# A change to a kernel

A Trainium2 kernel in raw Bass. Each change is traced through the code before it is run; then its result is given, and at the end why.

## The inputs

From the reference program:

~~~python
kernel_name = 'mk_adaln_d1_jaxref_r4_d39cc9'
~~~

The reference program's inputs, by name, type and shape:

~~~text
L0_attn_x: float32 [1, 2048, 512]
L0_attn_Wqkv: float32 [512, 1536]
L0_attn_bqkv: float32 [1536]
L0_attn_Wout: float32 [512, 512]
L0_attn_bout: float32 [512]
L0_attn_slopes: float32 [16]
L0_ffn_gate_W_packed: int32 [4096, 256]
L0_ffn_gate_scales: float32 [4096, 16]
L0_ffn_up_W_packed: int32 [4096, 256]
L0_ffn_up_scales: float32 [4096, 16]
L0_ffn_down_W_packed: int32 [512, 2048]
L0_ffn_down_scales: float32 [512, 128]
L0_c: float32 [1, 512]
L0_wmod: float32 [512, 3072]
~~~

## The kernel

This version passes the check below. Parts that the changes do not touch are left out, as marked.

~~~python
from contextlib import ExitStack
import concourse.bass as bass
from concourse import mybir
F32 = mybir.dt.float32
F16 = mybir.dt.float16
I32 = mybir.dt.int32
ALU = mybir.AluOpType
ACT = mybir.ActivationFunctionType
P = 128
N = 2048
D = 512
KT = D // P
H = 16
HD = D // H
R = P // HD
C = P
NCH = N // C
GC = 4
G = NCH // GC
GT = GC * C
F = 4096
FC = 512
NF = F // FC
FT = FC // P
NT = N // GT
STEPS = NT * FT
UNITS = 12
EPS = 1e-5
W_SCALE = 2.0 ** 8
ATT_SCALE = 2.0 ** -4
MLP_SCALE = 2.0 ** -3
CODE_SCALE = 2.0 ** 14
CODE_MASK = 0x8E000000 - (1 << 32)
GELU_A = 0.7978845608028654
GELU_B = 0.044715
def adaln_block_kernel(nc, x, wmod, cond, wqkv, bqkv, bqk_cols, wout, bout, slopes, slopes_rg, codes, scales, out):
    with ExitStack() as ctx:
        def sb(name, shape, dt=F32):
            return ctx.enter_context(nc.sbuf_tensor(name, shape, dt))
        def sem(name):
            return ctx.enter_context(nc.semaphore(name))
# ... lines 42 to 53 left out
        vv = qkv[:, 4096:6144].rearrange("p (c n) -> p c n", c=GC)
# ... lines 55 to 62 left out
        pk = stage[:, 0:3072].bitcast(I32).rearrange("p (t m n) -> p t m n", t=2, m=3)
        scl = [stage[:, 3072:4608].rearrange("p (m n) -> p m n", m=3),
               h1[:, 0:3072].bitcast(F32).rearrange("p (m n) -> p m n", m=3)]
        wf = sb("wf", [P, 2, D])
        mask = sb("mask", [P, R * KT * C])
        mask_r = mask[:, :].rearrange("p (r n) -> p r n", r=R)
        pr = sb("pr", [P, R * KT * C])
        pr_r = pr[:, :].rearrange("p (r n) -> p r n", r=R)
        pr_rg = pr[:, :].rearrange("p (r g i) -> p r g i", r=R, g=KT)
        colsum = [wf[:, j, :] for j in range(2)]
        gt = [pr[:, 2 * D:3 * D], pr[:, 3 * D:4 * D]]
        T = [mask[:, j * D:(j + 1) * D] for j in range(2)]
        zhl = pr[:, 0:2 * D].bitcast(F16).rearrange("p (b s n) -> p b s n", b=2, s=2)
        qdec = sb("qdec", [P, KT * C])
        kdec = sb("kdec", [P, H])
        sdiag = sb("sdiag", [P, D])
        kd = sb("kd", [P, D])
        qd = sb("qd", [P, KT * C])
        S = sb("S", [P, 2, D])
        ga_bc = sb("ga_bc", [P, D])
        att_hl = sb("att_hl", [P, 2, D], F16)
        ht1 = [sb(f"ht1_{c}", [P, D])[:, :] for c in range(GC)]
        ht2 = [sb(f"ht2_{odd}", [P, D])[:, :] for odd in range(2)]
        ht = [ht1, ht2]
        xint = sb("xint", [P, D], I32)
        gb_bc = sb("gb_bc", [P, D])
        bga = sb("bga", [P, D])
        bv_bc = sb("bv_bc", [P, D])
        ident = sb("ident", [P, P])
        ones = sb("ones", [P, P])
        dif = kd[:, 0:P].bitcast(I32)
        difc = gt[0][:, 0:P]
        ge = gt[0][:, P:2 * P]
# ... lines 96 to 99 left out
        nsp = small[:, 20:24]
        bdec = small[:, 24:28]
        bqk = small[:, 28:36]
        nsl = small[:, 36:52]
# ... lines 104 to 113 left out
        ve = small[:, 62:63]
        rs = small[:, 63:64]
        slp = small[:, 76:92]
        tick, tick_x = small[:, 92:93], small[:, 93:94]
        ints = sb("ints", [P, 1], I32)
        mcol = sb("mcol", [P, 2, 2, KT])
        idxi = xint[:, 0:P]
        B = [ctx.enter_context(nc.psum_tensor(f"bank{b}", [P, 512], F32)) for b in range(8)]
        in_small, in_wmod0, in_wmod1, in_x0, in_x1, in_x, in_wout = (
            sem(n) for n in ("in_small", "in_wmod0", "in_wmod1", "in_x0", "in_x1", "in_x", "in_wout"))
        in_cond, in_rows = sem("in_cond"), sem("in_rows")
        in_wmod = [in_wmod0, in_wmod1]
        in_wq = [sem(f"in_wq{j}") for j in range(3)]
        in_half = [sem("in_half0"), sem("in_half1")]
        out_done = sem("out_done")
        iota_done, const_done, exp_done, mask_done, sdiag_done = (
            sem(n) for n in ("iota_done", "const_done", "exp_done", "mask_done", "sdiag_done"))
        silu_exp, silu_done, colsum_done, mod_mm, mod_row, gates_done = (
            sem(n) for n in ("silu_exp", "silu_done", "colsum_done", "mod_mm", "mod_row", "gates_done"))
        col_mm, col_done = sem("col_mm"), sem("col_done")
        wq_hi, wq_lo, wo_f, wo_hi, wo_lo = (sem(n) for n in ("wq_hi", "wq_lo", "wo_f", "wo_hi", "wo_lo"))
        dve_chain, pool_chain = sem("dve_chain"), sem("pool_chain")
        stats4_done, rstd4_done, norm1_done = (sem(n) for n in ("stats4_done", "rstd4_done", "norm1_done"))
        stats2_done, rstd2_done, norm2_done = (sem(n) for n in ("stats2_done", "rstd2_done", "norm2_done"))
        lt_done = [sem("lt1_done"), sem("lt2_done")]
        hm_done = [sem("hm1_done"), sem("hm2_done")]
        hhi_done = [sem("h1hi_done"), sem("h2hi_done")]
        hlo_done = [sem("h1lo_done"), sem("h2lo_done")]
        xb_done, x1_done = sem("xb_done"), sem("x1_done")
        qk_mm, qk_done, v_mm, v_done = (sem(n) for n in ("qk_mm", "qk_done", "v_mm", "v_done"))
        kt_mm, kd_done, sc_mm, pr_done = (sem(n) for n in ("kt_mm", "kd_done", "sc_mm", "pr_done"))
        st_mm, S_done, qd_done = (sem(n) for n in ("st_mm", "S_done", "qd_done"))
        av_mm, ahi_done, alo_done, wo_mm = (sem(n) for n in ("av_mm", "ahi_done", "alo_done", "wo_mm"))
        wf_done, whi_done, wlo_done = (sem(n) for n in ("wf_done", "whi_done", "wlo_done"))
        gate_mm, up_mm, dn_mm = (sem(n) for n in ("gate_mm", "up_mm", "dn_mm"))
        sq_done, u_done, th_done, w_done, z_done, zhi_done, zlo_done, acc_done = (
            sem(n) for n in ("sq_done", "u_done", "th_done", "w_done", "z_done", "zhi_done", "zlo_done", "acc_done"))
        block = ctx.enter_context(nc.Block())
        def wait(eng, s_, v_):
            if not (isinstance(v_, int) and v_ <= 0):
                eng.wait_ge(s_, v_)
        def xrow(n):
            return xs[:, bass.ds(n * D, D)]
        MODS = ["sa", "ca", "ga", "sb", "cb", "gb"]
        PIECES = ["sa", "ca", "ga", "gb", "sb", "cb"]
        def chunk0_unit(U):
            return ffw[0][:, U // 6, U // 3 % 2, :, U % 3, :]
        def chunk0_slot(c):
            return range(4 + 2 * c, 6 + 2 * c) if c > 0 else ()
        @block.sync
        def _(sp):
            sp.dma_start(cT, cond).then_inc(in_cond, 16)
            wm = wmod.rearrange("(k p) (s n) -> p k s n", p=P, s=6)
            def load_wmod(j):
                if j > 1:
                    sp.wait_ge(colsum_done, j - 1)
                sp.dma_start(wm_in[j % 2], wm[:, :, MODS.index(PIECES[j]), :]).then_inc(in_wmod[j % 2], 16)
            xv = x.rearrange("(g c p) n -> g p c n", p=P, c=GC)
            wqv = wqkv.rearrange("(k p) (j n) -> j p k n", p=P, j=3)
            def load_x(g, landed):
                sp.dma_start(xs[:, g * GC * D:(g + 1) * GC * D].rearrange("p (c n) -> p c n", c=GC),
                             xv[g]).then_inc(landed, 16)
            def load_wq(j):
                sp.dma_start(wq_in[j], wqv[j]).then_inc(in_wq[j], 16)
# ... lines 178 to 181 left out
            for r in range(R):
                sp.dma_start(spart[HD * r:HD * r + HD, :],
                             slopes_rg[r:r + 1, :].to_broadcast([HD, KT])).then_inc(in_small, 16)
            row = slopes.rearrange("(a n) -> a n", a=1)
            sp.dma_start(slp, row.to_broadcast([P, H])).then_inc(in_small, 16)
# ... lines 187 to 200 left out
            def load_half(c, t):
                sp.dma_start(pk[:, t, :, :], codes[bass.ds(c, 1), t].rearrange("a p m n -> (a p) m n")).then_inc(in_half[t], 16)
                src = scales[bass.ds(c, 1), t].rearrange("a b m n -> (a b) (m n)").unsqueeze(1)
                sp.dma_start(scl[t].rearrange("p m n -> p (m n)"),
                             src.to_broadcast([8, 16, 3 * D])).then_inc(in_half[t], 16)
# ... lines 206 to 219 left out
        def _(pool):
            nc.gpsimd.iota(dif, pattern=[[1, P]], base=0, channel_multiplier=-1).then_inc(iota_done, 1)
            nc.gpsimd.iota(idxi, pattern=[[1, P]], base=0, channel_multiplier=0).then_inc(iota_done, 1)
            nc.gpsimd.iota(ints[:, :], pattern=[[1, 1]], base=C, channel_multiplier=-1).then_inc(iota_done, 1)
            nc.gpsimd.memset(epow4, -0.5)
            nc.gpsimd.memset(epsc4, EPS).then_inc(pool_chain, 1)
            chain = [1]
            def ln1_rstd(g, base):
                pool.wait_ge(stats4_done, g + 1)
                nc.gpsimd.tensor_tensor(ve4, mv4.rearrange("p (c two) -> p two c", two=2)[:, 1, :], epsc4,
                                        ALU.add).then_inc(pool_chain, 1)
                pool.wait_ge(pool_chain, base + 1)
                nc.gpsimd.tensor_tensor(rs4, ve4, epow4, ALU.pow).then_inc(rstd4_done, 1)
            def ln2_rstd(n, base):
                pool.wait_ge(stats2_done, n + 1)
                nc.gpsimd.tensor_tensor(ve, mv[:, 1:2], epsc, ALU.add).then_inc(pool_chain, 1)
                pool.wait_ge(pool_chain, base + 1)
                nc.gpsimd.tensor_tensor(rs, ve, epow, ALU.pow).then_inc(rstd2_done, 1)
            def add_bias(m):
                nc.gpsimd.tensor_tensor(xrow(m), xrow(m), bga[:, :], ALU.add).then_inc(xb_done, 1)
            def decayed_q(n, c):
                wait(pool, av_mm, n)
                nc.gpsimd.tensor_tensor(qd[:, :].rearrange("p (g i) -> p g i", g=KT), qT[:, :, c * C:(c + 1) * C],
                                        qdec[:, :].rearrange("p (g i) -> p g i", g=KT), ALU.mult).then_inc(qd_done, 1)
            def group(g, base, first=False, last=False):
                k = 0
                if not first:
                    ln2_rstd(g * GC - 1, base)
                    k += 1
                if not last:
                    ln1_rstd(g + 1, base + k)
                    k += 1
                if not last:
                    for c in range(GC):
                        pool.wait_ge(norm1_done, (g * GC + GC) + (c + 1))
                        add_bias((g + 1) * GC + c)
                pool.wait_ge(qk_done, g * 8 + 4)
                for c in range(GC):
                    decayed_q(g * GC + c, c)
                    if c > 0:
                        ln2_rstd(g * GC + c - 1, base + k)
                        k += 1
                return k
            pool.wait_ge(pool_chain, 1)
            ln1_rstd(0, chain[0])
            chain[0] += 1
            pool.wait_ge(gates_done, 2)
            for m in range(GC):
                add_bias(m)
            pool.wait_ge(exp_done, 6)
            chain[0] += group(0, chain[0], first=True)
            per = 1 + GC
            base = chain[0]
            with pool.Fori(1, G - 1) as g:
                assert group(g, (g - 1) * per + base) == per
            base += (G - 2) * per
            base += group(G - 1, base, last=True)
            ln2_rstd(NCH - 1, base)
        @block.scalar
        def _(act):
            act.wait_ge(in_cond, 16)
            nc.scalar.activation(ce, cT, ACT.Exp, scale=-1.0).then_inc(silu_exp, 1)
            def mod_rows(j):
                act.wait_ge(mod_mm, j + 1)
                nc.scalar.copy((ga_bc, gb_bc)[j][:, :], B[6 + j][:, :]).then_inc(mod_row, 1)
            def modulate(ln, m, i, col):
                act.wait_ge(lt_done[ln], m + 1)
                h = ht[ln][i]
                for k in range(KT):
                    cols = slice(k * C, (k + 1) * C)
                    ins = nc.scalar.activation(h[:, cols], B[(5, 7)[ln]][:, cols], ACT.Identity,
                                               bias=mcol[:, ln, 0, k:k + 1], scale=mcol[:, ln, 1, k:k + 1])
                ins.then_inc(hm_done[ln], 1)
                act.wait_ge(hm_done[ln], m + 1)
                dstT = h1_hl[:, 0, :, col:col + C] if ln == 0 else h2hi[:, :, bass.ds(col, C)]
                nc.scalar.copy(dstT, h.rearrange("p (k t) -> p k t", k=KT)).then_inc(hhi_done[ln], 1)
            def wqkv_hi(j):
                act.wait_ge(in_wq[j], 16)
                for k in range(KT):
                    nc.scalar.activation(wqkv_hl[:, j, 0, k, :], wq_in[j][:, k, :], ACT.Copy,
                                         scale=W_SCALE).then_inc(wq_hi, 1)
            def mask_exp(r):
                for g in range(KT):
                    h = R * g + r
                    nc.scalar.activation(mask_r[:, r, g * C:(g + 1) * C], difc, ACT.Exp,
                                         scale=nsl[:, h:h + 1]).then_inc(exp_done, 1)
            wqkv_hi(0)
            act.wait_ge(col_done, 1)
            for k in range(KT):
                act.wait_ge(lt_done[0], k + 1)
                nc.scalar.activation(ht1[k], B[k][:, :], ACT.Identity, bias=mcol[:, 0, 0, k:k + 1],
                                     scale=mcol[:, 0, 1, k:k + 1]).then_inc(hm_done[0], 1)
                act.wait_ge(hm_done[0], k + 1)
                nc.scalar.copy(h1_hl[:, 0, k, :], ht1[k]).then_inc(hhi_done[0], 1)
            wqkv_hi(1)
            act.wait_ge(const_done, 1)
            def beside_qk(i):
                if i == 0:
                    wqkv_hi(2)
                elif i == 1:
                    nc.scalar.activation(bdec, nsp, ACT.Exp, scale=float(C)).then_inc(exp_done, 1)
                    nc.scalar.activation(kdec[:, :], nsl, ACT.Exp, scale=cj).then_inc(exp_done, 1)
                    for g in range(KT):
                        nc.scalar.activation(qdec[:, g * C:(g + 1) * C], idx, ACT.Exp, scale=nsp[:, g:g + 1]).then_inc(exp_done, 1)
                    mask_exp(0)
                elif i == 2:
# ... lines 326 to 331 left out
            def att_hi(n):
                act.wait_ge(av_mm, n + 1)
                nc.scalar.activation(att_hl[:, 0, :], B[6][:, :], ACT.Copy, scale=ATT_SCALE).then_inc(ahi_done, 1)
            def qk_out(g, i):
                act.wait_ge(qk_mm, g * 8 + i + 1)
                dstT = (qT, kT)[i // KT][:, i % KT, :]
                nc.scalar.activation(dstT, B[i % 4][:, :], ACT.Identity, bias=bqk[:, i:i + 1],
                                     scale=1.0 / W_SCALE).then_inc(qk_done, 1)
            def weight_hi(U, dstW):
                act.wait_ge(wf_done, U + 1)
                nc.scalar.copy(dstW[:, 0], wf[:, U % 2, :]).then_inc(whi_done, 1)
            def group(g, first=False, last=False):
                for i in range(8):
                    qk_out(g, i)
                    if first:
                        beside_qk(i)
                    else:
                        if i == 0:
                            modulate(1, g * GC - 2, 0, (g * GC - 2) * C)
                        if i == 5:
                            modulate(1, g * GC - 1, 1, (g * GC - 1) * C)
                    if last and i == 4:
                        act.wait_ge(qk_mm, NCH * 2 - 4)
                        for U in range(3):
                            weight_hi(U, chunk0_unit(U))
                if first:
                    for k in range(KT):
                        act.wait_ge(wo_f, k + 1)
                        nc.scalar.copy(wo_hl[:, 0, k, :], wo_in[:, k, :]).then_inc(wo_hi, 1)
                if last:
                    act.wait_ge(qk_mm, NCH * 2)
                    for U in range(3, 6):
                        weight_hi(U, chunk0_unit(U))
                for c in range(GC):
                    n = g * GC + c
                    units = chunk0_slot(c) if last else ()
                    if last:
                        act.wait_ge(v_mm, NCH)
                    for U in units:
                        weight_hi(U, chunk0_unit(U))
                    if not (last and c == GC - 1):
                        act.wait_ge(st_mm, n + 1)
                        nc.scalar.copy(S[:, (c + 1) % 2, :], B[5][:, :]).then_inc(S_done, 1)
                    att_hi(n)
                    if not last:
                        modulate(0, n + GC, c, c * C)
                    if c > 1:
                        if first and c == 2:
                            act.wait_ge(col_done, 2)
                        modulate(1, n - 2, c % 2, (n - 2) * C)
            group(0, first=True)
            with act.Fori(1, G - 1) as g:
                group(g)
            group(G - 1, last=True)
            def chunk(c, par, first=False, last=False):
                for t in range(NT):
                    for ft in range(FT):
                        s = c * STEPS + (t * FT + ft)
                        b = ft % 2
                        act.wait_ge(gate_mm, s + 1)
                        if not (first and t == 0 and ft < 2):
                            act.wait_ge(zlo_done, s - 1)
                        nc.scalar.activation(T[b], B[b][:, :], ACT.Square, scale=1.0 / W_SCALE).then_inc(sq_done, 1)
                        if first and t == 0 and ft == 0:
                            modulate(1, NCH - 2, 0, (NCH - 2) * C)
                        act.wait_ge(u_done, s + 1)
                        nc.scalar.activation(T[b], T[b], ACT.Tanh, scale=GELU_A * GELU_B / W_SCALE).then_inc(th_done, 1)
                        if ft > 0 and not last:
                            th, nib, m = t // 2, t % 2, ft - 1
                            i = 3 * t + m
                            act.wait_ge(wf_done, c * UNITS + (UNITS + i + 1))
                            wait(act, dn_mm, c * (STEPS * GC))
                            nc.scalar.copy(ffw[1 - par][:, th, nib, 0, m, :], wf[:, i % 2, :]).then_inc(whi_done, 1)
                        act.wait_ge(z_done, s + 1)
                        if not (first and t == 0 and ft < 2):
                            act.wait_ge(dn_mm, c * (STEPS * GC) + GC * (t * FT + ft - 1))
                        nc.scalar.copy(zhl[:, b, 0, :], T[b]).then_inc(zhi_done, 1)
                        if first and t == 0 and ft == 0:
                            modulate(1, NCH - 1, 1, (NCH - 1) * C)
            chunk(0, 0, first=True)
            with act.Fori(0, (NF - 2) // 2) as cp:
                chunk(cp * 2 + 1, 1)
                chunk(cp * 2 + 2, 0)
            chunk(NF - 1, 1, last=True)
        @block.vector
        def _(dve):
            links = [0]
            def link(ins, base, k):
                ins.then_inc(dve_chain, 1)
                dve.wait_ge(dve_chain, base + k)
            def link0(ins):
                links[0] += 1
                link(ins, links[0], 0)
            V = nc.vector
            V.memset(ones[:, :], 1.0)
            V.memset(S[:, 0, :], 0.0).then_inc(S_done, 1)
            dve.wait_ge(iota_done, 3)
            V.tensor_scalar(ident[:, :], dif, 0.0, None, ALU.is_equal)
            V.tensor_scalar(difc, dif, 0.0, None, ALU.max)
            V.tensor_scalar(ge, dif, 0.0, None, ALU.is_ge)
            V.tensor_copy(idx, idxi)
            V.tensor_copy(cj, ints[:, :])
            dve.wait_ge(in_cond, 16)
            dve.wait_ge(silu_exp, 1)
            link0(V.tensor_scalar(c1, ce, 1.0, None, ALU.add))
            link0(V.reciprocal(ce, c1))
            V.tensor_tensor(sil, cT, ce, ALU.mult).then_inc(silu_done, 1)
            def mod_sum(j, base):
                dve.wait_ge(in_wmod[j % 2], 16 * (j // 2 + 1))
                if j > 1:
                    dve.wait_ge(*((col_mm, j - 1) if j < 4 else (mod_mm, j - 3)))
                w, t = wm_in[j % 2], colsum[j % 2]
                link(V.tensor_scalar(t, w[:, 0, :], sil[:, 0:1], None, ALU.mult), base, 1)
                for k in range(1, KT):
                    ins = V.scalar_tensor_tensor(t, w[:, k, :], sil[:, k:k + 1], t, ALU.mult, ALU.add)
                    if k < KT - 1:
                        link(ins, base, k + 1)
                ins.then_inc(colsum_done, 1)
                return KT - 1
            def columns(ln):
                dve.wait_ge(col_mm, 2 * ln + 2)
                bank = B[(5, 7)[ln]]
                V.tensor_copy(mcol[:, ln, 0, :], bank[:, 0:KT])
                V.tensor_scalar(mcol[:, ln, 1, :], bank[:, KT:2 * KT], 1.0, None, ALU.add).then_inc(col_done, 1)
            def ln1(g, base, k):
                for c in range(GC):
                    ins = V.bn_stats(stat4[:, 6 * c:6 * c + 6], xrow(g * GC + c))
                ins.then_inc(dve_chain, 1)
                dve.wait_ge(dve_chain, base + k)
                V.memset(tick, 0.0)
                for c in range(GC):
                    ins = V.bn_aggr(mv4[:, 2 * c:2 * c + 2], stat4[:, 6 * c:6 * c + 6])
                ins.then_inc(stats4_done, 1)
            def ln1_normalise(g, c):
                return V.tensor_scalar(ht1[c], xrow(g * GC + c), mv4[:, 2 * c:2 * c + 1], rs4[:, c:c + 1],
                                       ALU.subtract, ALU.mult)
            def ln2_normalise(n, odd):
                dve.wait_ge(rstd2_done, n + 1)
                V.tensor_scalar(ht2[odd], xrow(n), mv[:, 0:1], rs, ALU.subtract, ALU.mult).then_inc(norm2_done, 1)
            def split_lo(ln, m, i, col):
                dve.wait_ge(hhi_done[ln], m + 1)
                hi, lo = ((h1_hl[:, j, :, col:col + C] for j in range(2)) if ln == 0 else
                          (h[:, :, bass.ds(col, C)] for h in (h2hi, h2lo)))
                V.tensor_tensor(lo, ht[ln][i].rearrange("p (k t) -> p k t", k=KT), hi,
                                ALU.subtract).then_inc(hlo_done[ln], 1)
            def wq_split(j, tiles=range(KT)):
                for k in tiles:
                    dve.wait_ge(wq_hi, j * KT + k + 1)
                    V.scalar_tensor_tensor(wqkv_hl[:, j, 1, k, :], wq_in[j][:, k, :], W_SCALE,
                                           wqkv_hl[:, j, 0, k, :], ALU.mult, ALU.subtract).then_inc(wq_lo, 1)
            dve.wait_ge(in_x0, 16)
            links[0] += 1
# ... lines 484 to 493 left out
            for k in range(KT):
                dve.wait_ge(hhi_done[0], k + 1)
                V.tensor_tensor(h1_hl[:, 1, k, :], ht1[k], h1_hl[:, 0, k, :], ALU.subtract).then_inc(hlo_done[0], 1)
            dve.wait_ge(in_small, 16 * 6)
            V.tensor_scalar(nsp, spart, -1.0, None, ALU.mult)
            V.tensor_scalar(nsl, slp, -1.0, None, ALU.mult).then_inc(const_done, 1)
            wq_split(1)
            wq_split(2)
            links[0] += mod_sum(2, links[0])
            links[0] += mod_sum(3, links[0])
            dve.wait_ge(exp_done, 6 + R * KT)
            for r in range(R):
                m3 = mask_r[:, r, :].rearrange("p (g i) -> p g i", g=KT)
                V.tensor_tensor(m3, m3, ge.unsqueeze(1).to_broadcast([P, KT, C]), ALU.mult).then_inc(mask_done, 1)
            for g in range(KT):
                ins = V.tensor_scalar(sdiag[:, g * C:(g + 1) * C], ident[:, :], bdec[:, g:g + 1], None, ALU.mult)
            ins.then_inc(sdiag_done, 1)
            def guard(g_bc):
                V.tensor_scalar(gt[0], g_bc[:, :], 0.0, 2.0, ALU.is_ge, ALU.mult)
                link0(V.scalar_tensor_tensor(gt[1], g_bc[:, :], -1.0, g_bc[:, :], ALU.mult, ALU.max))
                link0(V.tensor_scalar(gt[1], gt[1], 0.25, None, ALU.max))
                return V.scalar_tensor_tensor(g_bc[:, :], gt[0], -1.0, gt[1], ALU.add, ALU.mult)
            dve.wait_ge(mask_done, R)
            dve.wait_ge(in_rows, 32)
            dve.wait_ge(mod_row, 1)
            guard(ga_bc).then_inc(gates_done, 1)
            dve.wait_ge(gates_done, 1)
            V.tensor_tensor(bga[:, :], bga[:, :], ga_bc[:, :], ALU.mult).then_inc(gates_done, 1)
            dve.wait_ge(in_wout, 16)
            for k in range(KT):
                V.scalar_tensor_tensor(wo_in[:, k, :], wo_in[:, k, :], W_SCALE, ga_bc[:, :], ALU.mult,
                                       ALU.mult).then_inc(wo_f, 1)
            dve.wait_ge(mod_row, 2)
            guard(gb_bc).then_inc(gates_done, 1)
            dve.wait_ge(gates_done, 3)
            def att_lo(n):
                dve.wait_ge(ahi_done, n + 1)
                V.scalar_tensor_tensor(att_hl[:, 1, :], B[6][:, :], ATT_SCALE, att_hl[:, 0, :], ALU.mult,
                                       ALU.subtract).then_inc(alo_done, 1)
            def residual(n, k0, base):
                dve.wait_ge(wo_mm, n + 1)
                dve.wait_ge(xb_done, n + 1)
                V.scalar_tensor_tensor(xrow(n), B[4][:, :], 1.0 / (W_SCALE * ATT_SCALE), xrow(n), ALU.mult,
                                       ALU.add).then_inc(x1_done, 1)
                dve.wait_ge(x1_done, n + 1)
                V.memset(tick, 0.0)
                V.bn_stats(stat, xrow(n)).then_inc(dve_chain, 1)
                dve.wait_ge(dve_chain, base + k0)
                V.memset(tick, 0.0)
                V.bn_aggr(mv, stat).then_inc(stats2_done, 1)
            def v_out(g, c):
                dve.wait_ge(v_mm, g * GC + c + 1)
                V.scalar_tensor_tensor(vv[:, c, :], B[c][:, :], 1.0 / W_SCALE, bv_bc[:, :], ALU.mult,
                                       ALU.add).then_inc(v_done, 1)
            def decode(i, th, nib, m, k, base):
                codes_t = pk[:, th, m, :]
                sc_t = scl[th][:, m, :]
                if m == 2 and nib == 0:
                    V.tensor_tensor(sc_t, sc_t, gb_bc[:, :], ALU.mult)
                link(V.tensor_scalar(xint[:, :], codes_t, 28 - 4 * nib, 3, ALU.logical_shift_left,
                                     ALU.arith_shift_right), base, k + 1)
                link(V.tensor_scalar(xint[:, :], xint[:, :], CODE_MASK, None, ALU.bitwise_and), base, k + 2)
                val = xint[:, :].bitcast(F16).rearrange("p (n two) -> p n two", two=2)[:, :, 1]
                V.scalar_tensor_tensor(wf[:, i % 2, :], val, CODE_SCALE * W_SCALE, sc_t, ALU.mult,
                                       ALU.mult).then_inc(wf_done, 1)
                return 2
            def weight_lo(U, i, dstW):
                dve.wait_ge(whi_done, U + 1)
                V.tensor_tensor(dstW[:, 1], wf[:, i % 2, :], dstW[:, 0], ALU.subtract).then_inc(wlo_done, 1)
            def chunk0(U, k, base):
                wait(dve, wf_done, U)
                used = decode(U, U // 6, U // 3 % 2, U % 3, k, base)
                if U > 0:
                    weight_lo(U - 1, U - 1, chunk0_unit(U - 1))
                return used
            def decayed_k(n):
                dve.wait_ge(kt_mm, n + 1)
                V.tensor_tensor(kd[:, :].rearrange("p (h d) -> p h d", h=H),
                                B[4][:, :].rearrange("p (h d) -> p h d", h=H),
                                kdec[:, :].unsqueeze(2).to_broadcast([P, H, HD]), ALU.mult).then_inc(kd_done, 1)
            def slot(n, c, base, first, last):
                k = 0
                units = chunk0_slot(c) if last else ()
                if not (last and c == GC - 1):
                    decayed_k(n)
                if c > 1:
                    ln2_normalise(n - 2, c % 2)
                if c > 0 and not last:
                    split_lo(0, n + (GC - 1), c - 1, (c - 1) * C)
                if last and c == 1:
                    dve.wait_ge(in_half[1], 32)
                for U in units:
                    k += chunk0(U, k, base)
                for r in range(R):
                    dve.wait_ge(sc_mm, R * n + r + 1)
                    V.tensor_tensor(pr_r[:, r, :], B[r][:, :], mask_r[:, r, :], ALU.mult).then_inc(pr_done, 1)
                if last and c == GC - 1:
                    weight_lo(UNITS - 1, UNITS - 1, chunk0_unit(UNITS - 1))
                if c == GC - 1:
                    split_lo(1, n - 3, (c + 1) % 2, (n - 3) * C)
                if first and c == 0:
                    for kk in range(KT):
                        dve.wait_ge(wo_hi, kk + 1)
                        V.tensor_tensor(wo_hl[:, 1, kk, :], wo_in[:, kk, :], wo_hl[:, 0, kk, :],
                                        ALU.subtract).then_inc(wo_lo, 1)
                elif first and c < 3:
                    k += mod_sum(c + 3, base + k)
                if c > 0:
                    k += 1
                    residual(n - 1, k, base)
                att_lo(n)
                if first and c == 2:
                    columns(1)
                if c == GC - 1:
                    ln2_normalise(n - 1, (c + 1) % 2)
                    if not last:
                        split_lo(0, n + GC, c, c * C)
                    split_lo(1, n - 2, c % 2, (n - 2) * C)
                return k
            def group(g, base, first=False, last=False):
                k = 0
                p3 = g * GC - 1
                if not first:
                    k += 1
                    residual(p3, k, base)
                if not last:
                    dve.wait_ge(*((in_x1, 16) if first else (in_x, 32)))
                    V.memset(tick_x, 0.0)
                    k += 1
                    ln1(g + 1, base, k)
                    dve.wait_ge(rstd4_done, g + 2)
                    for c in range(GC):
                        ln1_normalise(g + 1, c).then_inc(norm1_done, 1)
                if not first:
                    ln2_normalise(p3, 1)
                    split_lo(1, p3 - 1, 0, (p3 - 1) * C)
                if last:
                    dve.wait_ge(in_half[0], 32)
                    for U in range(3):
                        k += chunk0(U, k, base)
                if not first:
                    split_lo(1, p3, 1, p3 * C)
                for c in range(GC):
                    if last and c < 3:
                        k += chunk0(3 + c, k, base)
                    v_out(g, c)
                for c in range(GC):
                    k += slot(g * GC + c, c, base + k, first, last)
                return k
# ... lines 643 to 652 left out
            def accumulate(tile_no, t):
                for q in range(GC):
                    n = t * GC + q
                    dve.wait_ge(dn_mm, tile_no * (FT * GC) + ((FT - 1) * GC + q + 1))
                    V.scalar_tensor_tensor(xs[:, n * D:(n + 1) * D], B[4 + q][:, :], 1.0 / (W_SCALE * MLP_SCALE),
                                           xs[:, n * D:(n + 1) * D], ALU.mult, ALU.add).then_inc(acc_done, 1)
            def chunk(c, par, base, first=False, last=False):
                k = 0
                for t in range(NT):
                    for ft in range(FT):
# ... lines 663 to 667 left out
                        dve.wait_ge(sq_done, s + 1)
                        V.scalar_tensor_tensor(T[b], T[b], 1.0 / GELU_B, B[b][:, :], ALU.add, ALU.mult).then_inc(u_done, 1)
                        if first and t == 0 and ft == 0:
                            ln2_normalise(NCH - 1, 1)
# ... lines 672 to 675 left out
                        dve.wait_ge(th_done, s + 1)
                        V.scalar_tensor_tensor(T[b], T[b], 1.0, B[b][:, :], ALU.add, ALU.mult).then_inc(w_done, 1)
                        dve.wait_ge(w_done, s + 1)
                        dve.wait_ge(up_mm, s + 1)
                        V.scalar_tensor_tensor(T[b], T[b], 0.5 * MLP_SCALE / (W_SCALE * W_SCALE), B[2 + b][:, :],
                                               ALU.mult, ALU.mult).then_inc(z_done, 1)
                        dve.wait_ge(zhi_done, s + 1)
                        V.tensor_tensor(zhl[:, b, 1, :], T[b], zhl[:, b, 0, :], ALU.subtract).then_inc(zlo_done, 1)
# ... lines 684 to 699 left out
        def _(pe):
            T_ = nc.tensor
            def mod_row_mm(j):
                pe.wait_ge(colsum_done, j + 3)
                T_.matmul(B[6 + j][:, :], ones[:, :], colsum[j], start=True, stop=True).then_inc(mod_mm, 1)
            def mod_columns(j, bank):
                pe.wait_ge(colsum_done, j + 1)
                for k in range(KT):
                    w = colsum[j % 2][:, k * P:(k + 1) * P]
                    if bank == 7:
                        w = colsum[j % 2].rearrange("p (j q two) -> p j two q", j=2, two=2)[:, k // 2, k % 2, :]
                    col = j % 2 * KT + k
                    ins = T_.matmul(B[bank][:, col:col + 1], w, ones[:, 0:1], start=True, stop=True)
                ins.then_inc(col_mm, 1)
            def transpose4(bank, src, landed):
                for k in range(KT):
                    ins = T_.transpose(B[bank][:, k * P:(k + 1) * P], src(k), ident[:, :])
                ins.then_inc(landed, 1)
            def ln1_transpose(c, bank):
                transpose4(bank, lambda k: ht1[c][:, k * P:(k + 1) * P], lt_done[0])
            def three(out_, whi, wlo, mhi, mlo, start, stop):
                T_.matmul(out_, whi, mhi, start=start, stop=False)
                T_.matmul(out_, whi, mlo, start=False, stop=False)
                return T_.matmul(out_, wlo, mhi, start=False, stop=stop)
            def qk_tile(g, i, first):
                b = i % 4
                if i >= 4:
                    pe.wait_ge(qk_done, g * 8 + i - 3)
                j, col = i // KT, i % KT * P
                for k in range(KT):
                    if first and i == 0:
                        pe.wait_ge(hhi_done[0], k + 1)
                        pe.wait_ge(hlo_done[0], k + 1)
                    ins = three(B[b][:, :], wqkv_hl[:, j, 0, k, col:col + P], wqkv_hl[:, j, 1, k, col:col + P],
                                h1_hl[:, 0, k, :], h1_hl[:, 1, k, :], k == 0, k == KT - 1)
                ins.then_inc(qk_mm, 1)
            def v_tile(g, c):
                pe.wait_ge(qk_done, g * 8 + 5 + c)
                for k in range(KT):
                    ins = three(B[c][:, :], h1_hl[:, 0, k, c * C:(c + 1) * C], h1_hl[:, 1, k, c * C:(c + 1) * C],
                                wqkv_hl[:, 2, 0, k, :], wqkv_hl[:, 2, 1, k, :], k == 0, k == KT - 1)
                ins.then_inc(v_mm, 1)
            def out_proj(n, tiles=range(KT)):
                pe.wait_ge(ahi_done, n + 1)
                pe.wait_ge(alo_done, n + 1)
                for k in tiles:
                    a = att_hl[:, :, k * P:(k + 1) * P]
                    ins = three(B[4][:, :], a[:, 0, :], a[:, 1, :], wo_hl[:, 0, k, :], wo_hl[:, 1, k, :], k == 0, k == KT - 1)
                if k == KT - 1:
                    ins.then_inc(wo_mm, 1)
            def ln2(m, odd):
                pe.wait_ge(norm2_done, m + 1)
                wait(pe, hm_done[1], m)
                h = ht2[odd].rearrange("p (j q two) -> p j two q", j=2, two=2)
                transpose4(7, lambda k: h[:, k // 2, k % 2, :], lt_done[1])
            mod_columns(0, 5)
            for c in range(GC):
                pe.wait_ge(norm1_done, c + 1)
                for k in range(KT):
                    ins = T_.transpose(B[k][:, c * C:(c + 1) * C], ht1[c][:, k * P:(k + 1) * P], ident[:, :])
                    if c == GC - 1:
                        ins.then_inc(lt_done[0], 1)
            mod_columns(1, 5)
            def transpose_k(g, c):
                if c == 0:
                    pe.wait_ge(qk_done, g * 8 + 8)
                    wait(pe, x1_done, g * GC)
                elif c > 1:
                    pe.wait_ge(x1_done, g * GC + (c - 1))
                else:
                    pe.wait_ge(kd_done, g * GC + c)
                transpose4(4, lambda k: kT[:, k, c * C:(c + 1) * C], kt_mm)
            def scores(n, c, tiles=range(KT)):
                for k in tiles:
                    for r in range(R):
                        if c == 0 and k == 0:
                            pe.wait_ge(v_done, n + r + 1)
                        rows = slice(HD * r, HD * r + HD)
                        ins = T_.matmul(B[r][:, k * C:(k + 1) * C], kT[rows, k, c * C:(c + 1) * C],
                                        qT[rows, k, c * C:(c + 1) * C], start=True, stop=True)
                        if k == KT - 1:
                            ins.then_inc(sc_mm, 1)
            def new_state(n, c, last):
                pe.wait_ge(kd_done, n + 1)
                if not (c > 0 and last):
                    pe.wait_ge(hm_done[0], n + GC)
                pe.wait_ge(S_done, n + 1)
                for k in range(KT):
                    cols = slice(k * P, (k + 1) * P)
                    T_.matmul(B[5][:, cols], sdiag[:, cols], S[:, c % 2, cols], start=(k == 0), stop=False,
                              skip_group_check=True)
                for k in range(KT):
                    for r in range(R):
                        h0 = (R * k + r) * HD
                        ins = T_.matmul(B[5][HD * r:HD * r + HD, h0:h0 + HD], kd[:, h0:h0 + HD],
                                        vv[:, c, h0:h0 + HD], start=False, stop=(k == KT - 1 and r == R - 1),
                                        skip_group_check=True)
                ins.then_inc(st_mm, 1)
            def slot(g, c, first, last):
                n = g * GC + c
                state = not (last and c == GC - 1)
                if state:
                    transpose_k(g, c)
                if first and c == 1:
                    pe.wait_ge(wo_lo, KT)
                if c == 0:
                    scores(n, c)
                else:
                    scores(n, c, range(0, 2))
                    if state:
                        pe.wait_ge(kd_done, n + 1)
                    else:
                        pe.wait_ge(x1_done, n - 1)
                    out_proj(n - 1, range(0, 2))
                    scores(n, c, range(2, KT))
                    out_proj(n - 1, range(2, KT))
                if state:
                    new_state(n, c, last)
                pe.wait_ge(qd_done, n + 1)
                pe.wait_ge(S_done, n + 1)
                for k in range(KT):
                    T_.matmul(B[6][:, k * P:(k + 1) * P], S[:, c % 2, k * P:(k + 1) * P], qd[:, k * P:(k + 1) * P],
                              start=(k == 0), stop=False, skip_group_check=True)
                for r in range(R):
                    pe.wait_ge(pr_done, R * n + r + 1)
                    for k in range(KT):
                        h0 = (R * k + r) * HD
                        ins = T_.matmul(B[6][HD * r:HD * r + HD, k * P:(k + 1) * P], vv[:, c, h0:h0 + HD],
                                        pr_rg[:, r, k, :], start=False,
                                        stop=(r == R - 1 and k == KT - 1), skip_group_check=True)
                ins.then_inc(av_mm, 1)
                if first and c == 2:
                    mod_columns(4, 7)
                    mod_columns(5, 7)
                if not last:
                    pe.wait_ge(norm1_done, n + GC + 1)
                    pe.wait_ge(S_done, n + 2)
                    ln1_transpose(c, 5)
                if c > 1:
                    if first and c == 2:
                        pe.wait_ge(col_done, 2)
                    ln2(n - 2, c % 2)
            def group(g, first=False, last=False):
                if not first:
                    out_proj(g * GC - 1)
                    pe.wait_ge(hhi_done[0], g * GC + GC)
                    pe.wait_ge(hlo_done[0], g * GC + GC)
                for i in range(8):
                    if first and i % KT == 0:
                        pe.wait_ge(wq_lo, (i // KT + 1) * KT)
                    qk_tile(g, i, first)
                    if first and i in (5, 6):
                        mod_row_mm(i - 5)
                    if not first:
                        if i == 0:
                            ln2(g * GC - 2, 0)
                        if i == 5:
                            ln2(g * GC - 1, 1)
                if first:
                    pe.wait_ge(wq_lo, 3 * KT)
                for c in range(GC):
                    v_tile(g, c)
                if first:
                    pe.wait_ge(sdiag_done, 1)
                    pe.wait_ge(mod_row, 2)
                for c in range(GC):
                    slot(g, c, first, last)
            group(0, first=True)
            with pe.Fori(1, G - 1) as g:
                group(g)
            group(G - 1, last=True)
            def gate_up(c, par, t, ft, first_steps):
                s = c * STEPS + t * FT + ft
                for m, (sem_free, sem_out) in enumerate(((w_done, gate_mm), (z_done, up_mm))):
                    if not first_steps:
                        pe.wait_ge(sem_free, s - 1)
                    for k in range(KT):
                        w = ffw[par][:, k // 2, k % 2, :, m, ft * P:(ft + 1) * P]
                        ins = three(B[2 * m + ft % 2][:, :], w[:, 0, :], w[:, 1, :],
                                    h2hi[:, k, bass.ds(t * GT, GT)], h2lo[:, k, bass.ds(t * GT, GT)],
                                    k == 0, k == KT - 1)
                    ins.then_inc(sem_out, 1)
            def down(s, par, tile_no, ft, first_tile=False):
                pe.wait_ge(zhi_done, s + 1)
                pe.wait_ge(zlo_done, s + 1)
                for q in range(GC):
                    if ft == 0 and not first_tile:
                        pe.wait_ge(acc_done, tile_no * GC + (q + 1 - GC))
                    z = zhl[:, ft % 2, :, q * P:(q + 1) * P]
                    w = ffw[par][:, ft // 2, ft % 2, :, 2, :]
                    ins = three(B[4 + q][:, :], z[:, 0, :], z[:, 1, :], w[:, 0, :], w[:, 1, :], ft == 0, ft == FT - 1)
                    ins.then_inc(dn_mm, 1)
            def weights_ready(c, missing):
                pe.wait_ge(whi_done, c * UNITS + (UNITS - missing))
                pe.wait_ge(wlo_done, c * UNITS + (UNITS - missing))
            def chunk(c, par, first=False):
                weights_ready(c, 1)
                s0 = c * STEPS
# ... lines 898 to 932 left out
def kernel(**inputs):
# ... lines 934 to 937 left out
    def up_codes(w):
        w = w.reshape(NF, 2, P, 2, 2, P)
        return w.transpose(0, 4, 5, 1, 3, 2).reshape(NF, 2, P, FC)
    def up_scales(s):
        s = s.reshape(NF, 2, P, 2, 2, 8)
        return s.transpose(0, 4, 5, 1, 3, 2).reshape(NF, 2, 8, FC)
# ... lines 944 to 956 left out
    aps = {name: nc.dram_tensor(name, v.shape, mybir.dt.from_np(v.dtype), kind="ExternalInput").ap()
           for name, v in arrays.items()}
    out = nc.dram_tensor("out", (N, D), F32, kind="ExternalOutput").ap()
# ... lines 960 to 963 left out
~~~

## The check

Each version is built for the chip and then run in the instruction-level simulator with its race detector on. The run must end, and the outputs must be finite and agree with the reference within bounds. A version can fail by a data race, a semaphore race, a deadlock, NaN or inf, wrong values, a read of memory that it has not written, or a refusal by the build. The simulator fills memory that was never written with NaN and refuses most reads of bytes that still belong to an earlier tile.

## Change 1, to the kernel above

~~~diff
--- before.py
+++ after.py
@@ -75,7 +75,7 @@
         zhl = pr[:, 0:2 * D].bitcast(F16).rearrange("p (b s n) -> p b s n", b=2, s=2)
         qdec = sb("qdec", [P, KT * C])
         kdec = sb("kdec", [P, H])
-        sdiag = sb("sdiag", [P, D])
+        sdec, Sc, Sd, kv = (sb(n, [P, KT * HD]) for n in ("sdec", "Sc", "Sd", "kv"))
         kd = sb("kd", [P, D])
         qd = sb("qd", [P, KT * C])
         S = sb("S", [P, 2, D])
@@ -126,8 +126,8 @@
         in_wq = [sem(f"in_wq{j}") for j in range(3)]
         in_half = [sem("in_half0"), sem("in_half1")]
         out_done = sem("out_done")
-        iota_done, const_done, exp_done, mask_done, sdiag_done = (
-            sem(n) for n in ("iota_done", "const_done", "exp_done", "mask_done", "sdiag_done"))
+        iota_done, const_done, exp_done, mask_done, sdec_done = (
+            sem(n) for n in ("iota_done", "const_done", "exp_done", "mask_done", "sdec_done"))
         silu_exp, silu_done, colsum_done, mod_mm, mod_row, gates_done = (
             sem(n) for n in ("silu_exp", "silu_done", "colsum_done", "mod_mm", "mod_row", "gates_done"))
         col_mm, col_done = sem("col_mm"), sem("col_done")
@@ -142,7 +142,7 @@
         xb_done, x1_done = sem("xb_done"), sem("x1_done")
         qk_mm, qk_done, v_mm, v_done = (sem(n) for n in ("qk_mm", "qk_done", "v_mm", "v_done"))
         kt_mm, kd_done, sc_mm, pr_done = (sem(n) for n in ("kt_mm", "kd_done", "sc_mm", "pr_done"))
-        st_mm, S_done, qd_done = (sem(n) for n in ("st_mm", "S_done", "qd_done"))
+        kv_mm, kv_done, Sc_done, S_done, qd_done = (sem(n) for n in ("kv_mm", "kv_done", "Sc_done", "S_done", "qd_done"))
         av_mm, ahi_done, alo_done, wo_mm = (sem(n) for n in ("av_mm", "ahi_done", "alo_done", "wo_mm"))
         wf_done, whi_done, wlo_done = (sem(n) for n in ("wf_done", "whi_done", "wlo_done"))
         gate_mm, up_mm, dn_mm = (sem(n) for n in ("gate_mm", "up_mm", "dn_mm"))
@@ -241,6 +241,13 @@
                 wait(pool, av_mm, n)
                 nc.gpsimd.tensor_tensor(qd[:, :].rearrange("p (g i) -> p g i", g=KT), qT[:, :, c * C:(c + 1) * C],
                                         qdec[:, :].rearrange("p (g i) -> p g i", g=KT), ALU.mult).then_inc(qd_done, 1)
+            def state(n, base):
+                wait(pool, Sc_done, n)
+                nc.gpsimd.tensor_tensor(Sd[:, :], Sc[:, :], sdec[:, :], ALU.mult).then_inc(pool_chain, 1)
+                pool.wait_ge(pool_chain, base + 1)
+                pool.wait_ge(kv_done, n + 1)
+                pool.wait_ge(S_done, n + 1)
+                nc.gpsimd.tensor_tensor(Sc[:, :], Sd[:, :], kv[:, :], ALU.add).then_inc(Sc_done, 1)
             def group(g, base, first=False, last=False):
                 k = 0
                 if not first:
@@ -256,6 +263,9 @@
                 pool.wait_ge(qk_done, g * 8 + 4)
                 for c in range(GC):
                     decayed_q(g * GC + c, c)
+                    if not (last and c == GC - 1):
+                        state(g * GC + c, base + k)
+                        k += 1
                     if c > 0:
                         ln2_rstd(g * GC + c - 1, base + k)
                         k += 1
@@ -267,8 +277,9 @@
             for m in range(GC):
                 add_bias(m)
             pool.wait_ge(exp_done, 6)
+            pool.wait_ge(sdec_done, 1)
             chain[0] += group(0, chain[0], first=True)
-            per = 1 + GC
+            per = 1 + GC + GC
             base = chain[0]
             with pool.Fori(1, G - 1) as g:
                 assert group(g, (g - 1) * per + base) == per
@@ -370,11 +381,19 @@
                     for U in units:
                         weight_hi(U, chunk0_unit(U))
                     if not (last and c == GC - 1):
-                        act.wait_ge(st_mm, n + 1)
-                        nc.scalar.copy(S[:, (c + 1) % 2, :], B[5][:, :]).then_inc(S_done, 1)
+                        act.wait_ge(kv_mm, n + 1)
+                        wait(act, Sc_done, n)
+                        nc.scalar.copy(kv[:, :], B[5][:, 0:KT * HD]).then_inc(kv_done, 1)
                     att_hi(n)
                     if not last:
                         modulate(0, n + GC, c, c * C)
+                    if not (last and c == GC - 1):
+                        act.wait_ge(Sc_done, n + 1)
+                        for r in range(R):
+                            rows = slice(HD * r, HD * r + HD)
+                            block = S[rows, (c + 1) % 2, :].rearrange("p (g r e) -> p r g e", g=KT, r=R)[:, r]
+                            ins = nc.scalar.copy(block, Sc[rows, :].rearrange("p (g e) -> p g e", g=KT))
+                        ins.then_inc(S_done, 1)
                     if c > 1:
                         if first and c == 2:
                             act.wait_ge(col_done, 2)
@@ -424,7 +443,8 @@
                 link(ins, links[0], 0)
             V = nc.vector
             V.memset(ones[:, :], 1.0)
-            V.memset(S[:, 0, :], 0.0).then_inc(S_done, 1)
+            V.memset(Sc[:, :], 0.0)
+            V.memset(S[:, :, :], 0.0).then_inc(S_done, 1)
             dve.wait_ge(iota_done, 3)
             V.tensor_scalar(ident[:, :], dif, 0.0, None, ALU.is_equal)
             V.tensor_scalar(difc, dif, 0.0, None, ALU.max)
@@ -506,8 +526,8 @@
                 m3 = mask_r[:, r, :].rearrange("p (g i) -> p g i", g=KT)
                 V.tensor_tensor(m3, m3, ge.unsqueeze(1).to_broadcast([P, KT, C]), ALU.mult).then_inc(mask_done, 1)
             for g in range(KT):
-                ins = V.tensor_scalar(sdiag[:, g * C:(g + 1) * C], ident[:, :], bdec[:, g:g + 1], None, ALU.mult)
-            ins.then_inc(sdiag_done, 1)
+                ins = V.tensor_scalar(sdec[:, g * HD:(g + 1) * HD], ones[:, 0:HD], bdec[:, g:g + 1], None, ALU.mult)
+            ins.then_inc(sdec_done, 1)
             def guard(g_bc):
                 V.tensor_scalar(gt[0], g_bc[:, :], 0.0, 2.0, ALU.is_ge, ALU.mult)
                 link0(V.scalar_tensor_tensor(gt[1], g_bc[:, :], -1.0, g_bc[:, :], ALU.mult, ALU.max))
@@ -779,22 +799,18 @@
                                         qT[rows, k, c * C:(c + 1) * C], start=True, stop=True)
                         if k == KT - 1:
                             ins.then_inc(sc_mm, 1)
-            def new_state(n, c, last):
+            def state_update(n, c, last):
                 pe.wait_ge(kd_done, n + 1)
-                if not (c > 0 and last):
+                if c > 0 and last:
+                    pe.wait_ge(kv_done, n)
+                else:
                     pe.wait_ge(hm_done[0], n + GC)
-                pe.wait_ge(S_done, n + 1)
-                for k in range(KT):
-                    cols = slice(k * P, (k + 1) * P)
-                    T_.matmul(B[5][:, cols], sdiag[:, cols], S[:, c % 2, cols], start=(k == 0), stop=False,
-                              skip_group_check=True)
                 for k in range(KT):
                     for r in range(R):
                         h0 = (R * k + r) * HD
-                        ins = T_.matmul(B[5][HD * r:HD * r + HD, h0:h0 + HD], kd[:, h0:h0 + HD],
-                                        vv[:, c, h0:h0 + HD], start=False, stop=(k == KT - 1 and r == R - 1),
-                                        skip_group_check=True)
-                ins.then_inc(st_mm, 1)
+                        ins = T_.matmul(B[5][HD * r:HD * r + HD, k * HD:(k + 1) * HD], kd[:, h0:h0 + HD],
+                                        vv[:, c, h0:h0 + HD], start=True, stop=True)
+                ins.then_inc(kv_mm, 1)
             def slot(g, c, first, last):
                 n = g * GC + c
                 state = not (last and c == GC - 1)
@@ -814,7 +830,7 @@
                     scores(n, c, range(2, KT))
                     out_proj(n - 1, range(2, KT))
                 if state:
-                    new_state(n, c, last)
+                    state_update(n, c, last)
                 pe.wait_ge(qd_done, n + 1)
                 pe.wait_ge(S_done, n + 1)
                 for k in range(KT):
@@ -833,7 +849,7 @@
                     mod_columns(5, 7)
                 if not last:
                     pe.wait_ge(norm1_done, n + GC + 1)
-                    pe.wait_ge(S_done, n + 2)
+                    pe.wait_ge(kv_done, n + 1)
                     ln1_transpose(c, 5)
                 if c > 1:
                     if first and c == 2:
@@ -860,7 +876,6 @@
                 for c in range(GC):
                     v_tile(g, c)
                 if first:
-                    pe.wait_ge(sdiag_done, 1)
                     pe.wait_ge(mod_row, 2)
                 for c in range(GC):
                     slot(g, c, first, last)
~~~

### Trace

1. Hunks in order.
 - Allocation: `sdiag` [P, 512] goes; `sdec, Sc, Sd, kv` [P, 128] come.
 - Semaphores: `sdiag_done` becomes `sdec_done`; `st_mm` becomes `kv_mm, kv_done, Sc_done`.
 - Pool: new `state(n, base)`, called after `decayed_q` except in the final slot; `per` becomes 9; one wait on `sdec_done`.
 - ACT: copies `B[5][:, 0:128]` to `kv`, and after `modulate(0, ...)` makes four 32-row copies of `Sc` into `S`.
 - DVE: memsets `Sc` and all of `S`; fills `sdec`.
 - PE: `state_update` writes 16 blocks to B[5]; the diagonal matmuls go; `ln1_transpose` waits `kv_done`; the wait on `sdiag_done` goes.

2. Space and names. `sdiag` used 2048 bytes per partition and the four new tensors use 4 × 512 = 2048, so SBUF is unchanged. Semaphores grow by two, to about 80. The local `block` inside ACT's `group` shadows the outer `block` only in that function, and the decorators run in the outer scope. The generator variable `n` does not leak. No printed line still uses `sdiag`, `st_mm` or `new_state`.

3. Layout. Is the compact state the same matrix? Previously head R·k+r sat at rows 32r, columns 128k+32r. Now PE writes rows `HD * r`, columns `k * HD`, so B[5][:, 0:128] is fully covered by 4 × 4 blocks before ACT reads it. `S[rows, (c + 1) % 2, :].rearrange("p (g r e) -> p r g e", ...)[:, r]` gives columns 128g+32r+e, shape [32, 4, 32], and the source `p (g e)` has the same shape. The blocks outside the diagonal come from `V.memset(S[:, :, :], 0.0)`, both buffers. The old diagonal product scaled row p of column group g by `bdec[p, g]`; `sdec` holds that value over 32 columns. The recurrence is equal.

4. Operand legality. Pool touches only `Sc, sdec, Sd, kv, S_done` and other SBUF or semaphores, no PSUM. ACT's copies start at partitions 0, 32, 64, 96, the same for input and output. Each matmul has K=128, M=32 and output start 32r, the shapes of the removed block matmuls. All are `start=True, stop=True`. Does a later start in the same quadrant spoil an earlier block? The Trainium skill's PSUM page says that the first-matmul flag clears the written bits over bank × quadrant but not the data, and nothing accumulates onto these blocks, so every block keeps its value.

5. First values. Pool's first `Sd` product has no wait on `Sc_done` at n=0. Who orders the `Sc` memset? `pool.wait_ge(sdec_done, 1)`: the increment is on a DVE instruction issued after chained DVE waits (`link0` on later instructions), so the memset has finished. `sdec` reads `ones` and `bdec`; `ones` precedes those chained waits, and `dve.wait_ge(exp_done, 6 + R * KT)` covers `bdec`. `sdec_done` is raised on the last of the four in-order writes.

6. Pool chain counts. `chain` is 1 after the constants and 2 after `ln1_rstd(0)`. Group 0 adds 1 for `ln1`, 4 for `state`, 3 for `ln2`: 8, base 10. A middle group adds 1+1+4+3 = 9 = `per`, so the assert holds; g=1 starts at 10, g=2 at 19. The last starts at 28 and adds 1+3+3 = 7, so the final `ln2_rstd(15, 35)` waits for 36. Each increment is waited before the next, so no wait can be met by another increment.

7. `Sc`, `Sd`, `kv` hazards. Trip n=0: ACT copies `kv`, `kv_done`=1; Pool adds, `Sc_done`=1; ACT copies `S`, `S_done`=2. Trip n=5: Pool waits `Sc_done` 5, multiplies, waits the chain, then `kv_done` 6 and `S_done` 6, the latter raised by ACT's copy of the previous `Sc`. So `Sc` is not overwritten while ACT reads it. `Sd` is rewritten only after `Sc_done` n, when the earlier add has read it. ACT rewrites `kv` after `wait(act, Sc_done, n)`, the same add. Last trip n=14: `Sc_done`=15, `S_done`=16, and slot 15 waits `S_done` 16. No stale read is found.

8. `S` buffers. ACT in slot n writes S[(c+1)%2], last read by PE in slot n-1. `att_hi(n)` has waited `av_mm` n+1, later than that reader. The last of the four copies carries `S_done`; the skill's PSUM page gives ScalarE a strict FIFO queue, and PE waits S_done n+1 before reading. The DVE memset precedes ACT's first write through `S_done` 1, Pool, then `Sc_done` 1.

9. Bank 5. In an ordinary slot the order is state matmuls, ACT's `kv` copy, `ln1_transpose` after `kv_done` n+1, `modulate` reads, and the next `state_update` after `hm_done[0]` n+GC. At n=0 that count is 4, reached by the initial `hm_done` increments, which come after `col_done` 1. At n=12 it is 16, from `modulate(0, 15)`. At n=13 and 14, `pe.wait_ge(kv_done, n)` covers the preceding ACT read. No collision remains.

10. Removed waits. The old `S_done` n+1 before the state matmuls guarded `S`, which they no longer read; it still stands before the `av` matmuls. `sdiag_done` guarded `sdiag`; does PE need it for anything else? B[6] and B[7] are freed by `mod_row` 2, `pr` is guarded by `pr_done`, `kd` by `kd_done`. Nothing printed depends on it.

11. Deadlock, ordinary slot n. ACT waits `Sc_done` n+1, from Pool `state(n)`, needing `kv_done` n+1 (ACT, earlier in the slot), `S_done` n+1 (ACT slot n-1), and Pool's earlier `ln2_rstd(n-2)`. That needs `residual(n-2)` in DVE slot n-1, which needs PE's `out_proj(n-2)` there. All lie behind, so the chain ends. At c=3 DVE waits `rstd2_done` n in `ln2_normalise(n-1)`, now behind `state(n)`; that needs `kv_mm` n+1, whose PE predecessors include `kd_done` n+1 and `alo_done` n, both already passed by DVE. At c=2 of group 0, `mod_columns(4/5)` needs `mod_sum(5)`, issued before DVE's `att_lo(2)`.

12. Deadlock, last group. ACT at c=1 does `weight_hi(6)` and `(7)` before copying `kv`; DVE decodes those units before its scores, with nothing waiting on `kv`. DVE at c=2 waits `rstd2_done` 13, from Pool after `state(13)`, needing ACT's `kv_done` 14, which follows units 6 and 7. At c=3 the same holds with `state(14)` and units 8 and 9, decoded in slot 2. Pool skips `state(15)`, as ACT and PE skip theirs.

13. Forecast. Counts, buffers and waits agree, and no cycle appears. The riskiest new access is Pool's in-place rewrite of `Sc` while ACT may still copy it to `S`; `pool.wait_ge(S_done, n + 1)` closes it. The left-out lines are not changed by the diff. A pass is expected.

Verdict before the run: it passes the check (chance of passing: 88 in 100).

### Result

The version passed the check.

## Why change 1 passed

A near version failed with a data race:

~~~text
RaceCondition: Serialization hazard (Pool instruction with Q7 core 0 reading SBUF partitions 32-47 then Pool instruction with Q7 core 2 reading SBUF partitions 32-47): the earlier instruction is Pool instruction #26 and engine Pool is only synchronized with Pool instructions through #24 when the current instruction issues; two Q7 cores both reading, or both writing, the same 16 SBUF partitions at the same time can corrupt data and hang the Pool engine (seen on trn2 hardware). Make the Pool engine wait for the earlier instruction's completion before it issues the current one.
Earlier instruction:
[cut]
~~~

From that version to this one (the hunks that bear on the fault; 2 others are left out):

~~~diff
--- before.py
+++ after.py
@@ -242,15 +242,11 @@
                 nc.gpsimd.tensor_tensor(qd[:, :].rearrange("p (g i) -> p g i", g=KT), qT[:, :, c * C:(c + 1) * C],
                                         qdec[:, :].rearrange("p (g i) -> p g i", g=KT), ALU.mult).then_inc(qd_done, 1)
-            def state(n, c, base):
-                pool.wait_ge(S_done, n + 1)
+            def state(n, base):
+                wait(pool, Sc_done, n)
                 nc.gpsimd.tensor_tensor(Sd[:, :], Sc[:, :], sdec[:, :], ALU.mult).then_inc(pool_chain, 1)
                 pool.wait_ge(pool_chain, base + 1)
                 pool.wait_ge(kv_done, n + 1)
-                for r in range(R):
-                    rows = slice(HD * r, HD * r + HD)
-                    block = S[rows, (c + 1) % 2, :].rearrange("p (g r e) -> p r g e", g=KT, r=R)[:, r]
-                    nc.gpsimd.tensor_tensor(block, Sd[rows, :].rearrange("p (g e) -> p g e", g=KT),
-                                            kv[rows, :].rearrange("p (g e) -> p g e", g=KT), ALU.add)
-                nc.gpsimd.tensor_tensor(Sc[:, :], Sd[:, :], kv[:, :], ALU.add).then_inc(S_done, 1)
+                pool.wait_ge(S_done, n + 1)
+                nc.gpsimd.tensor_tensor(Sc[:, :], Sd[:, :], kv[:, :], ALU.add).then_inc(Sc_done, 1)
             def group(g, base, first=False, last=False):
                 k = 0
@@ -387,9 +383,16 @@
                     if not (last and c == GC - 1):
                         act.wait_ge(kv_mm, n + 1)
-                        act.wait_ge(S_done, n + 1)
+                        wait(act, Sc_done, n)
                         nc.scalar.copy(kv[:, :], B[5][:, 0:KT * HD]).then_inc(kv_done, 1)
                     att_hi(n)
                     if not last:
                         modulate(0, n + GC, c, c * C)
+                    if not (last and c == GC - 1):
+                        act.wait_ge(Sc_done, n + 1)
+                        for r in range(R):
+                            rows = slice(HD * r, HD * r + HD)
+                            block = S[rows, (c + 1) % 2, :].rearrange("p (g r e) -> p r g e", g=KT, r=R)[:, r]
+                            ins = nc.scalar.copy(block, Sc[rows, :].rearrange("p (g e) -> p g e", g=KT))
+                        ins.then_inc(S_done, 1)
                     if c > 1:
                         if first and c == 2:
~~~

The easiest place to break was the new Pool function `state`. Pool has no barrier between its eight Q7 cores, and the cores are counted from the operand's start partition. The rule, which the message states, is that two cores must not both read, or both write, the same 16 partitions at once without a completion wait.

The near version issued one add per `rows = slice(HD * r, HD * r + HD)`, with no wait between them or before the full-height add into `Sc[:, :]`. At r = 1 the operand starts at partition 32, so core 0 reads 32-47. In the add over `Sd[:, :]` and `kv[:, :]`, starting at 0, core 2 reads 32-47. That is the pairing of cores in the message; the message cuts off the instruction texts, so the pair is likely these two adds.

In place of those five adds the passing version leaves Pool only `nc.gpsimd.tensor_tensor(Sc[:, :], Sd[:, :], kv[:, :], ALU.add)`. Every Pool compute operand whose definition is printed covers all 128 partitions from 0, so on these core k always meets 16k to 16k+15. The 32-row copies into `S` moved to ACT, with `Sc_done` telling ACT that `Sc` is ready and `pool.wait_ge(S_done, n + 1)` stopping Pool from overwriting it early. The hazard itself is real on trn2; how this version behaves on a chip was not run.

The trace in hindsight. The forecast was right. Steps 7 and 8 hold: Pool's rewrite of `Sc` waits for `S_done`, and ACT's reads wait for `Sc_done`. The chain counts 2, 10, 19, 28 and 36 recount correctly, and so do the waits for n=12 to 14. Step 11's chain fits only c = 2 and 3: before `state` at c = 0 and c = 1 of a later group, Pool's last `ln2_rstd` is `ln2_rstd(g * GC - 1, base)`, whose `residual` and `out_proj` stand at the start of the group.

The trace listed start partitions for ACT's copies in step 4 but never tested Pool's operands for which core serves which partitions, so the risk that the near version exposed was left unexamined; all full-height operands settle it. Steps 5 and 8 rely on in-order completion within DVE and ACT, which the pass accepts in the simulator only. Step 13's remark on left-out lines rested on the diff alone. The clean run settles the deadlock doubts of steps 11 and 12 for the simulator.

To carry over. When elementwise work moves onto Pool, compare the start partitions of Pool operands: if one starts at a different partition and overlaps another's partitions, and both are read or both written, Pool must wait for the earlier instruction's completion. Keeping all operands at start 0 and full height, with the row-block copies on ACT, avoids the clash here.
